# A change to a kernel

A Trainium2 kernel in Tile. Each change is traced through the code before it is run; then its result is given, and at the end why.

## The inputs

From the reference program:

~~~python
kernel_name = 'mk_adj_preln_d4_adj_256_d86bb6'
~~~

The reference program's inputs, by name, type and shape:

~~~text
x: float32 [128, 64, 256]
adj: float32 [64, 64]
L0_gnn_W1: float32 [512, 256]
L0_gnn_b1: float32 [512]
L0_gnn_g1: float32 [512]
L0_gnn_be1: float32 [512]
L0_gnn_W2: float32 [256, 512]
L0_gnn_b2: float32 [256]
L0_gnn_g2: float32 [256]
L0_gnn_be2: float32 [256]
L1_gnn_Wg0: float32 [256, 256]
L1_gnn_bg0: float32 [256]
L1_gnn_Wg1: float32 [256, 256]
L1_gnn_bg1: float32 [256]
L1_gnn_Wih: float32 [4, 1024, 256]
L1_gnn_Whh: float32 [4, 1024, 256]
L1_gnn_bih: float32 [4, 1024]
L1_gnn_bhh: float32 [4, 1024]
L2_gnn_Wqkv: float32 [256, 768]
L2_gnn_Wo: float32 [256, 256]
L3_gnn_W: float32 [256, 768]
~~~

## The kernel

This version passes the check below. Parts that the changes do not touch are left out, as marked.

~~~python
from contextlib import ExitStack
import concourse.bass as bass
import concourse.tile as tile
from concourse import mybir
from concourse.masks import make_identity
from concourse._compat import with_exitstack
F32 = mybir.dt.float32
AF = mybir.ActivationFunctionType
OP = mybir.AluOpType
AX = mybir.AxisListType
P = 128
EPS = 1e-5
# ... lines 13 to 36 left out
):
    nc = tc.nc
    B, T, D = x.shape
    H0 = w1t.shape[1]
    KD = D // P
    KH = H0 // P
    G = 4 * D
    KG = G // P
    SKIP = wih_t.shape[0]
    HEADS = 4
    HD = D // HEADS
    CH = 512
    NJ = CH // P
    NB = CH // T
    NCH = B * T // CH
    SUP = 2
    Q = P // 32
    assert 2 * T == P and D == 2 * P and HD * 2 == P and NCH % SUP == 0
    xr = x.rearrange("b t d -> (b t) d").rearrange("(c j p) d -> c p j d", j=NJ, p=P)
    outr = out.rearrange("b t d -> (b t) d").rearrange("(c j p) d -> c p j d", j=NJ, p=P)
    const = ctx.enter_context(tc.tile_pool(name="const", bufs=1))
    res = ctx.enter_context(tc.tile_pool(name="res", bufs=1))
    small = ctx.enter_context(tc.tile_pool(name="small", bufs=4))
    def pool(name, bufs, side="left"):
        stack = ExitStack()
        return stack.enter_context(tc.tile_pool(name=name, bufs=bufs, side=side,
                                                reuse_waits="tile")), stack.close
    psum = []
    def banks_of(stage, **tags):
        if psum:
            psum.pop()[2]()
        stack = ExitStack()
        psum.append((stack.enter_context(tc.tile_pool(name=stage, bufs=1, space=bass.MemoryType.PSUM,
                                                      reuse_waits="tile")), tags, stack.close))
    def bank(name, tag="ps"):
        return psum[0][0].tile([P, CH], F32, tag=tag, name=name, bufs=psum[0][1][tag])
# ... lines 73 to 77 left out
    def rsqrt(dst, src, eps):
        nc.gpsimd.tensor_scalar(dst, src, eps, None, op0=OP.add)
        nc.gpsimd.tensor_tensor(dst, dst, mhalf[:, : dst.shape[1]], OP.pow)
# ... lines 81 to 85 left out
    mask2 = const.tile([P, T], F32, name="mask2")
    mask3 = const.tile([P, 2 * T], F32, name="mask3")
    bn1_sb = const.tile([P, 3, KH], F32, name="bn1_sb")
    bn2_sb = const.tile([P, 3, KD], F32, name="bn2_sb")
    def degrees(setup, others):
# ... lines 91 to 94 left out
        nc.vector.tensor_reduce(deg, once, AX.X, OP.add)
# ... lines 96 to 98 left out
    def normalized(setup, an, dinv):
        rows = setup.tile([P, P], F32, name="rows")
        nc.vector.tensor_scalar(rows, an, dinv, None, op0=OP.mult)
        pt = bank("pt_ahat")
        nc.tensor.transpose(pt[:, :P], rows, ident)
        return pt
    def masks(setup):
# ... lines 106 to 110 left out
        for e in range(2):
            r = slice(e * T, (e + 1) * T)
            nc.vector.tensor_copy(mask2[r, :], causal[r, r])
            for i in range(2):
                nc.vector.tensor_scalar(mask3[r, i * T : (i + 1) * T], adj_bd[r, r], 0.0, NEG,
                                        op0=OP.is_equal, op1=OP.mult)
    def keep_busy(n, name):
        ps = bank(f"idle_{name}")
        for i in range(n):
            nc.tensor.transpose(ps[:, :P], ident, ident)
    def ln_stats(src, name, tiles=range(NJ)):
# ... lines 122 to 124 left out
        for i, j in enumerate(tiles):
            nc.vector.bn_stats(st[:, i, :], src[:, j, :])
# ... lines 127 to 130 left out
    def ln_moments(src, name, tiles):
# ... lines 132 to 134 left out
        for i, j in enumerate(tiles):
            nc.vector.bn_stats(st[:, i, :], src[:, j, :])
# ... lines 137 to 141 left out
    def ln_apply(dst, src, mv, rstd, name, tiles=range(NJ), by_pool=False):
# ... lines 143 to 149 left out
        for i, j in enumerate(tiles):
            nc.scalar.activation(dst[:, j, :], src[:, j, :], AF.Relu, bias=nmr[:, i : i + 1],
                                 scale=rstd[:, i : i + 1])
    def apply_halves(dst, src, stats, name):
# ... lines 154 to 156 left out
        for j in range(NJ):
            nc.scalar.activation(dst[:, j, :], src[:, j, :], AF.Relu, bias=nmr[:, j : j + 1],
# ... lines 159 to 161 left out
    def half(r):
        return slice(r * T, (r + 1) * T)
    def aggregate(src, mat, name):
        banks = [bank(f"agg{e}_{name}").rearrange("p (k j t) -> p k j t", j=NJ, t=T) for e in range(2)]
        for j in range(NJ):
            for k in range(KD):
                for i in range(2):
                    for e in range(2):
                        f = slice(k * P + i * T, k * P + (i + 1) * T)
                        nc.tensor.matmul(banks[e][half(i), k, j, :], src[half(e), j, f],
                                         mat[half(e), half(e)], start=True, stop=True)
        return [ps.rearrange("p k j t -> p (k j) t") for ps in banks]
    def to_channels(dst, src, name):
        for k in range(KD):
            ps = bank(f"tc{k}_{name}")
            pv = ps.rearrange("p (a r h n) -> p h r a n", a=Q, r=2, h=2)
            for j in range(NJ):
                nc.tensor.transpose(pv[:, j // 2, j % 2], src[:, j, k * P : (k + 1) * P], ident)
# ... lines 180 to 183 left out
    def to_tokens(src, name):
        banks = [bank(f"at{h}_{name}") for h in range(NJ // 2)]
        for j in range(NJ):
            for k in range(KD):
                f = j % 2 * D + k * P
                nc.tensor.transpose(banks[j // 2][:, f : f + P], src(k, j), ident)
        return banks
    dram = ctx.enter_context(tc.tile_pool(name="dram", bufs=4, space=bass.MemoryType.DRAM))
    def put(mid, name, tag="far", bufs=12):
        far = dram.tile([P, Q, CH * KD // Q], F32, tag=tag, name=f"far_{name}", bufs=bufs)
        nc.sync.dma_start(far, mid)
        return far
    def get(dst, far):
        src = far.rearrange("(a t) b n -> b t a n", a=Q)
        for b in range(Q):
            nc.sync.dma_start(dst[b * 32 : (b + 1) * 32], src[b])
    def reorder(dst, far, pairs):
        for i in range(2):
            for e in range(2):
                q = 2 * i + e if pairs else 2 * e + i
                v = far.rearrange("(x y n) (z r) d -> x y n z (r d)", x=2, y=2, r=2)
# ... lines 205 to 214 left out
    def add_squares(dst, base, src):
        for h in range(2):
            q = slice(h * Q // 2, (h + 1) * Q // 2)
            def part(a):
                return a.rearrange("p j (k q c) -> p q (j k) c", k=KD, q=Q)[:, q]
            nc.vector.tensor_add(part(dst), part(base), src[:, q].rearrange("p q (n c) -> p q n c", c=32))
    def bn_steps(stats, bn, pool, name, biased):
        n = stats.shape[1]
# ... lines 223 to 225 left out
        for m in range(n):
# ... lines 227 to 235 left out
            if not biased:
                nc.vector.scalar_tensor_tensor(sh[:, one], bn[:, 0, one], sc[:, one], sh[:, one],
                                               op0=OP.mult, op1=OP.add)
            yield sc, sh
    def differences(engine, dst, b11, b12, b21, b22, third=None):
# ... lines 241 to 245 left out
    GATES = (0, 2, 3, 1)
# ... lines 247 to 272 left out
    def apply0(c, *tiles):
# ... lines 274 to 278 left out
        for j in tiles:
            nc.scalar.activation(hs[c][:, j, :], xts[c][:, j, :], AF.Relu, bias=nmr[:, j : j + 1],
                                 scale=rstd[:, j : j + 1])
    def aggregate0(c, by_both=True):
        aggs[c] = l0.tile([P, KD, CH], F32, tag="agg", name=f"agg_{c}")
        dst = aggs[c].rearrange("p k (j e t) -> p e (k j) t", e=2, t=T)
        for e, ps in enumerate(aggregate(hs.pop(c), ahat_t, f"a{c}")):
# ... lines 286 to 297 left out
    def block1(c, m, agg):
        ps = bank(f"z1_{c}_{m}")
# ... lines 300 to 303 left out
    class Seven1:
        def __init__(self, c):
            self.c, self.banks = c, {}
            agg = aggs.pop(c)
            b = {(k, j): agg[:, k, halves2[j]] for k in range(KD) for j in range(2)}
            t = l0b.tile([P, KH, CH], F32, tag="h1", name=f"t1_{c}").rearrange("p k n -> p (k n)")
            n = CH // 2
            self.z = t[:, 4 * n : 6 * n]
            t = [t[:, i * n : (i + 1) * n] for i in range(4)]
            self.sums = differences(nc.gpsimd, t, b[0, 0], b[0, 1], b[1, 0], b[1, 1])
            self.at = {1: b[0, 0], 2: b[1, 0], 3: b[1, 1], 4: t[3], 5: t[0], 6: t[1], 7: t[2]}
        def product(self, kind, tag):
            first = tag not in self.banks
            if first:
                self.banks[tag] = bank(f"{tag}1_{self.c}")
            for i in range(2):
                if kind in (1, 2, 4):
                    m, k = {1: (0, 0), 2: (0, 1), 4: (1, 1)}[kind]
                    w = w1_sb[:, k, (2 * m + i) * P : (2 * m + i + 1) * P]
                else:
                    w = w1_sums[:, {5: 0, 6: 1, 7: 2, 3: 3}[kind], i * P : (i + 1) * P]
                nc.tensor.matmul(self.banks[tag][:, i * CH // 2 : (i + 1) * CH // 2], w, self.at[kind],
                                 start=first and not i, stop=True, skip_group_check=True)
        def part(self, m, j):
# ... lines 328 to 330 left out
        def copy(self, m, j, tag):
            nc.scalar.copy(self.part(m, j), self.ps(tag))
        def add(self, m, j, tag):
            nc.vector.tensor_add(self.part(m, j), self.part(m, j), self.ps(tag))
        def c11(self):
            nc.gpsimd.tensor_tensor(self.part(0, 0), self.part(0, 0),
                                    self.z.rearrange("p (i n) -> p i n", i=2), OP.add)
    def relu2(c, k):
        nc.scalar.activation(h1[c][:, k, :], z1[c][k], AF.Relu, bias=sh1[:, k : k + 1],
                             scale=sc1[:, k : k + 1])
    def product2(chunks, by_block):
        banks = {(c, m): bank(f"z2_{c}_{m}") for c in chunks for m in range(KD)}
# ... lines 343 to 353 left out
    class Seven2:
        def __init__(self, c):
            self.c, self.banks = c, {}
            self.b = {(k, j): a[:, :, halves2[j]] for k, a in enumerate(z1whole[c]) for j in range(2)}
        def relu(self, *ks):
            for k in ks:
                one = slice(k, k + 1)
                nc.scalar.activation(z1[self.c][k], z1[self.c][k], AF.Relu, bias=sh1[:, one],
                                     scale=sc1[:, one])
        def begin(self):
# ... lines 364 to 367 left out
            self.at = {1: b[0, 0], 2: b[1, 0], 3: b[1, 1], 4: t[3], 5: t[0], 6: t[1], 7: t[2]}
        def product(self, kind, tag):
            first = tag not in self.banks
            if first:
                self.banks[tag] = bank(f"{tag}2_{self.c}")[:, : CH // 2]
            for k in range(KH // 2):
                if kind in (1, 2, 4):
                    m, i = {1: (0, 0), 2: (0, 1), 4: (1, 1)}[kind]
                    w = w2_sb[:, i * KH // 2 + k, m * P : (m + 1) * P]
                else:
                    w = w2_sums[:, {5: 0, 6: 1, 7: 2, 3: 3}[kind], k, :]
                right = self.at[kind] if hasattr(self, "at") else self.b[{1: (0, 0), 2: (1, 0)}[kind]]
                nc.tensor.matmul(self.banks[tag], w, right[:, k, :], start=first and not k, stop=True,
                                 skip_group_check=True)
        def part(self, m, j):
            return z2[self.c][:, m, halves2[j]]
        def copy(self, m, j, tag):
            nc.scalar.copy(self.part(m, j), self.banks[tag])
        def add(self, m, j, tag):
            nc.vector.tensor_add(self.part(m, j), self.part(m, j), self.banks[tag])
        def stats(self, m):
            nc.vector.bn_stats(st2[:, m, self.c, :], z2[self.c][:, m, :])
    with tc.manual_schedule(engines={mybir.EngineType.PE, mybir.EngineType.DVE,
                                     mybir.EngineType.Activation, mybir.EngineType.Pool,
                                     mybir.EngineType.SP}):
        for e in range(2):
            r = slice(e * T, (e + 1) * T)
# ... lines 395 to 406 left out
        nc.vector.tensor_scalar(others, ident, -1.0, 1.0, op0=OP.mult, op1=OP.add)
# ... lines 408 to 450 left out
    def sums_of(dst, a):
        return [lambda d=d, u=u, v=v, op=op: nc.gpsimd.tensor_tensor(dst[:, d], u, v, op)
                for d, u, v, op in ((0, a[:, 0, 1], a[:, 1, 1], OP.add),
# ... lines 454 to 456 left out
    with tc.manual_schedule(engines={mybir.EngineType.PE, mybir.EngineType.DVE,
# ... lines 458 to 462 left out
        for _ in range(NJ):
# ... lines 464 to 484 left out
        for c in range(2, NCH - 1):
# ... lines 486 to 491 left out
            a.product(2, "Z")
# ... lines 493 to 495 left out
            if z:
                z.product(7, "X")
                z.add(1, 1, "X")
# ... lines 499 to 501 left out
            a.product(1, "X")
# ... lines 503 to 507 left out
            a.product(5, "Y")
# ... lines 509 to 512 left out
            if z:
                z.product(4, "X")
# ... lines 515 to 521 left out
            a.product(6, "X")
            a.copy(0, 1, "X")
            apply0(c + 2, 3)
            a.product(3, "Y")
            a.add(0, 1, "Y")
# ... lines 527 to 529 left out
        for m in range(KH):
            if not m:
                a.product(7, "X")
                a.add(1, 1, "X")
                stats1(c - 1, 0, 1)
            if m == 1:
                a.product(4, "X")
# ... lines 537 to 554 left out
    with tc.manual_schedule(engines={mybir.EngineType.PE}):
        banks = product2([0, 1], True)
# ... lines 557 to 570 left out
        def weight_transposes(blocks):
            for f in blocks:
                ps = bank(f"wt_{f}")
# ... lines 574 to 577 left out
        products_far = dram.tile([P, KD, 2 * D], F32, tag="wqv", name="wqv_far", bufs=1)
        def weight_products():
            products_sb = stage.tile([P, 16, P], F32, tag="ws", name="ws_p", bufs=2)[:, : 4 * KD]
            products_sb = products_sb.rearrange("p (k c) f -> p k (c f)", k=KD)
            products = [products_sb[:, :, i * D : (i + 1) * D] for i in range(2)]
            for m in range(KD):
                ps = bank(f"c1_{m}")
# ... lines 585 to 588 left out
            for a in range(KD):
                for dst, lhs, rhs in ((products[0], 0, wt[:, KD : 2 * KD, :]),
                                      (products[1], 2 * KD, wo_sb)):
                    ps = bank(f"wp_{a}_{lhs}")
# ... lines 593 to 596 left out
            nc.scalar.dma_start(products_far, products_sb)
            ps = bank("c2")
            for k in range(KD):
                nc.tensor.matmul(ps[:, :D], c1[:, k, :], wg1_st[:, k, :], start=(k == 0),
                                 stop=(k == KD - 1))
            return ps
        def weight_sums(p, q):
            w = stage.tile([P, 16, P], F32, tag="ws", name=f"ws_{p}_{q}", bufs=2)
            for i, src in enumerate((wih_t, whh_t)):
                nc.sync.dma_start(
                    w[:, 8 * i : 8 * i + 4, :].rearrange("p (k c) f -> p k (c f)", k=KD),
                    src[p - 1].rearrange("(k p) f -> p k f", p=P)[:, :, q * D : (q + 1) * D])
            yield
            v = w.rearrange("p (i b) f -> p i b f", i=2)
# ... lines 611 to 619 stand in the diff
    tc.no_sync_barrier()
    with tc.manual_schedule(engines={mybir.EngineType.PE, mybir.EngineType.DVE,
                                     mybir.EngineType.Activation, mybir.EngineType.Pool}):
        sevens = {c: Seven2(c) for c in range(2, NCH - 1)}
        sevens[2].relu(2, 3, 0, 1)
        for c in range(2, NCH - 1):
            a, b, z = sevens[c], sevens.get(c + 1), sevens.get(c - 1)
            weights = weight_sums(*wanted.pop(0)) if wanted else None
            if weights:
                next(weights)
            a.product(2, "Z")
            if c == 2:
                a.begin()
                for f in a.sums:
# ... lines 634 to 638 left out
            if z:
                z.product(7, "X")
                z.add(1, 1, "X")
            if b:
                b.relu(1)
            a.product(1, "X")
# ... lines 645 to 647 left out
            a.product(5, "Y")
# ... lines 649 to 651 left out
            a.add(0, 0, "Z")
# ... lines 653 to 655 left out
            if z:
                z.product(4, "X")
# ... lines 658 to 664 left out
            a.product(6, "X")
# ... lines 666 to 674 left out
            a.product(3, "Y")
            a.add(0, 1, "Y")
# ... lines 677 to 682 left out
        a.product(7, "X")
        a.add(1, 1, "X")
        a.stats(0)
        weight_transposes(range(2, 3 * KD))
        a.product(4, "X")
# ... lines 688 to 692 left out
        banks = product2([c], False)
# ... lines 694 to 703 left out
    w1, close_w1 = pool("w1", 1)
    l1, close_l1 = pool("l1", 2)
    l1r, close_l1r = pool("l1r", 2, "right")
    wg0_sb = w1.tile([P, KD, D], F32, name="wg0_sb")
    wg1_sb = w1.tile([P, KD, D], F32, name="wg1_sb")
    nc.sync.dma_start(wg0_sb, wg0.rearrange("(k p) f -> p k f", p=P))
    nc.sync.dma_start(wg1_sb, wg1.rearrange("(k p) f -> p k f", p=P))
    bias = const.tile([P, SKIP, KG], F32, name="bias")
    bias2 = const.tile([P, SKIP, KG], F32, name="bias2")
    nc.sync.dma_start(bias, bih)
    nc.sync.dma_start(bias2, bhh)
    wih1 = w1.tile([P, 3, 7, P], F32, name="wih1")
    def load_single():
        rest = l1.tile([P, KD, CH], F32, tag="cell", name="wih1_rest", bufs=1)[:, 0, : 3 * P]
        rest = rest.rearrange("p (g f) -> p g f", g=3)
        for g, q in enumerate(GATES[:3]):
            raw = wih_t[0].rearrange("(k p) (q f) -> p k q f", p=P, f=D)[:, :, q]
            nc.sync.dma_start(wih1[:, g, 0], raw[:, 0, :P])
            nc.sync.dma_start(rest[:, g], raw[:, 0, P:])
            nc.sync.dma_start(wih1[:, g, 1:3], raw[:, 1].rearrange("p (c f) -> p c f", c=KD))
        yield
        w = wih1.rearrange("p g s f -> p s g f")
        for dst, a, b, op in ((3, rest, w[:, 2], OP.add), (4, w[:, 3], w[:, 0], OP.subtract),
                              (5, w[:, 0], rest, OP.subtract), (6, w[:, 1], w[:, 4], OP.subtract)):
            nc.gpsimd.tensor_tensor(w[:, dst], a, b, op)
        yield
    coming = [(p, q) for _ in range(NCH // SUP) for p in range(2, SKIP + 1) for q in GATES]
    wsets = {}
# ... lines 732 to 738 stand in the diff
        one = slice(m, m + 1)
        if c == 0 and not m or c == 1:
            nc.scalar.activation(y[:, m, :], z2[c][:, m, :], AF.Identity, bias=sh2[:, one],
                                 scale=sc2[:, one])
        else:
            nc.vector.tensor_scalar(y[:, m, :], z2[c][:, m, :], sc2[:, one], sh2[:, one],
                                    op0=OP.mult, op1=OP.add)
    def conv_tile(c):
        t = l1.tile([P, KD * CH], F32, tag="cv", name=f"cv_{c}", bufs=2)
        return t.rearrange("p (k n) -> p k n", k=KD), t.rearrange("p (j d) -> p j d", d=D)
    def by_batch(agg):
        return agg.rearrange("p k (j e t) -> p e (k j) t", e=2, t=T)
    def product_v(c, agg):
        banks = [bank(f"v1_{c}_{m}") for m in range(KD)]
# ... lines 753 to 762 left out
    def product_u(c, v):
        banks = [bank(f"u1_{c}_{t}").rearrange("p (j d) -> p j d", d=D) for t in range(NJ // 2)]
# ... lines 765 to 769 left out
    def biased(u, banks):
        for t, ps in enumerate(banks):
# ... lines 772 to 776 left out
    def first_convolutions(c):
# ... lines 778 to 782 left out
        banks = to_tokens(lambda k, j: y[:, k, j * P : (j + 1) * P], f"b{c}")
# ... lines 784 to 786 left out
        for i, ps in enumerate(banks):
# ... lines 788 to 792 left out
        for i, part in enumerate(parts):
            ln_apply(h, xs[c], *stats[i], f"b{c}{i}", part)
            yield
        for e, ps in enumerate(aggregate(h, adjt_bd, f"b{c}")):
# ... lines 797 to 806 left out
        for e, ps in enumerate(aggregate(h, adjt_bd, f"c{c}")):
            to_hT(c, e, ps)
        yield
    def convolutions(c):
# ... lines 811 to 818 left out
        far = put(mid, f"y{c}")
        dst = y.rearrange("p k (q n) -> p (k q) n", q=2)
        get(dst, far)
# ... lines 822 to 829 left out
        banks = aggregate(h, adjt_bd, f"b{c}")
        yield
        for e, ps in enumerate(banks):
            nc.vector.tensor_copy(by_batch(y)[:, e], ps)
        yield
        banks = product_v(c, y)
        yield
        bounded(y, banks)
        yield
        banks = product_u(c, y)
        yield
        biased(h, banks)
        yield
        banks = aggregate(h, adjt_bd, f"c{c}")
        yield
# ... lines 845 to 851 stand in the diff
        inner = nb // 2 if odd else nb
        def tokens(k, s, j):
            v = hv[:, k, s : s + (nw - 1) * p + 1 : p, :]
            if odd:
                return v[:, :, j * inner : (j + 1) * inner]
            return v[:, j * nw // 2 : (j + 1) * nw // 2, :]
        return nw, nb, inner, tokens
# ... lines 859 to 871 stand in the diff
        bs = bias[:, p - 1, :]
        odd = nw % 2
        def cols(s):
            return slice(s, s + (nw - 1) * p + 1, p)
        def folded(t):
            return t.rearrange("p (a b) -> p a b", b=inner)
        def columns_of(t):
            return t.rearrange("p (j a b) -> p j a b", j=2, b=inner)
        def natural(t):
            if odd:
                return t.rearrange("p a (j b) -> p j a b", j=2)
            return t.rearrange("p (j a) b -> p j a b", j=2)
        gates = l1.tile([P, 4, KD, CH], F32, tag="gates", name=f"gates_{name}", bufs=1)
        cells = l1.tile([P, KD, CH], F32, tag="cell", name=f"cell_{name}", bufs=1)
        hn = l1.tile([P, KD, CH], F32, tag="hs", name=f"hs_{name}", bufs=1)
        hd = l1.tile([P, 4, CH // 2], F32, tag="hd", name=f"hd_{name}", bufs=1)
        def gate(q, c, part=slice(0, n)):
            return gates[:, q, c, part]
        def act(q, c, part, src):
            nc.scalar.activation(gate(q, c, part), src, AF.Tanh if q == 2 else AF.Sigmoid,
                                 bias=bs[:, q * KD + c : q * KD + c + 1])
        halves = [slice(0, m), slice(m, n)]
        every = slice(0, n)
        def new_state(s, c, part, engine=nc.vector):
            if s < p - 1:
                nc.vector.tensor_mul(hn[:, c, part], gate(3, c, part), gate(2, c, part))
            elif part == every:
                nc.vector.tensor_mul(natural(hv[:, c, cols(s), :]), columns_of(gate(3, c)),
                                     columns_of(gate(2, c)))
            else:
                j = halves.index(part)
                engine.tensor_tensor(tokens(c, s, j), folded(gate(3, c, part)),
                                     folded(gate(2, c, part)), OP.mult)
        b = {(k, j): hn[:, k, halves[j]] for k in range(KD) for j in range(2)}
# ... lines 906 to 939 stand in the diff
            def __init__(self, q, s):
                self.q, self.s = q, s
                self.banks, self.of = {}, {1: "x", 6: "x", 7: "x", 4: "x", 5: "y", 2: "z", 3: "z"}
            def psum(self, kind):
                return self.banks[self.of[kind]][:, m:n] if kind == 3 else self.banks[self.of[kind]][:, :m]
            def product(self, kind, parts="xh"):
                tag = self.of[kind]
                for part in parts:
                    first = tag not in self.banks
                    if first:
                        self.banks[tag] = bank(f"{tag}{self.q}_{name}_{self.s}", tag)
                    i = "xh".index(part)
                    nc.tensor.matmul(folded(self.psum(kind)), wsets[p, self.q][:, BLOCKS[kind][i], :],
                                     (ox[self.s] if part == "x" else oh)[kind], start=first,
                                     stop=(part == "h"), skip_group_check=True)
            def copy(self, kind):
                nc.scalar.copy(gate(self.q, kind // 5, halves[kind // 5]), self.psum(kind))
            def add(self, dst, a, kind):
                nc.vector.tensor_add(gate(self.q, *dst), gate(self.q, *a), self.psum(kind))
            def c11(self):
                self.add((0, halves[0]), (0, halves[0]), 2)
            def u4(self):
                self.add((0, halves[1]), (1, halves[1]), 6)
            def c12(self):
                self.add((0, halves[1]), (0, halves[1]), 3)
            def c22(self):
                self.add((1, halves[1]), (1, halves[1]), 7)
            def act(self, part):
                if part == 0:
                    act(self.q, 0, every, gate(self.q, 0))
                elif part == 1:
                    act(self.q, 1, halves[1], gate(self.q, 1, halves[1]))
                else:
                    act(self.q, 1, halves[0], self.psum(4))
        def each(us, *fs):
            for f in fs:
                for u in us:
                    f(u)
        def pe(kind, parts="xh"):
            return lambda u: u.product(kind, parts)
# ... lines 980 to 986 stand in the diff
            B = [Unit(q, s) for q in (1, 3)]
            if not last:
                ox[s + 1] = operands_x(p, hv, name, s + 1)
            each(A, pe(5, "h"), do("copy", 5), pe(1), do("copy", 1), pe(3, "h"), pe(6, "x"), pe(6, "h"),
                 pe(2, "h"), do("u4"), do("c11"), do("c12"))
            each(B, pe(5), do("copy", 5))
            each(A, do("act", 0), pe(7), do("c22"), do("act", 1))
            each(B[:1], pe(3), pe(2))
            each(A, pe(4), do("act", 2))
            if last:
                load_sets(2)
            nc.gpsimd.tensor_mul(gates[:, 0, :, :n], gates[:, 0, :, :n], gates[:, 2, :, :n])
            each(B[1:], pe(3), pe(2))
            each(B, pe(1), do("copy", 1))
            yield
            each(B, pe(6))
            A = [] if last else [Unit(q, s + 1) for q in (0, 2)]
            each(A, pe(5, "x"))
            def cell(c, part):
                nc.vector.tensor_mul(cells[:, c, part], cells[:, c, part], gate(1, c, part))
                nc.vector.tensor_add(cells[:, c, part], cells[:, c, part], gate(0, c, part))
                nc.scalar.activation(gate(2, c, part), cells[:, c, part], AF.Tanh)
            if last:
                each(B[:1], do("u4"), do("c11"), pe(7))
                each(B[1:], do("u4"), pe(7))
                each(B[:1], do("c22"), do("c12"), do("act", 0))
                each(B[1:], do("c22"), do("c11"), do("c12"), do("act", 0))
                cell(0, every)
            else:
                for u in B:
                    each([u], do("u4"), do("c11"), do("c12"), do("act", 0))
                cell(0, every)
                each(B, pe(7), do("c22"))
            each(B, do("act", 1))
            each(A[:1], pe(3, "x"), pe(2, "x"))
            new_state(s, 0, every)
            if not last:
                dh[0]()
            each(A[1:], pe(3, "x"), pe(2, "x"))
            each(B, pe(4))
            B[0].act(2)
            cell(1, halves[1])
            B[1].act(2)
            cell(1, halves[0])
            new_state(s, 1, halves[1])
            if not last:
                dh[1]()
            new_state(s, 1, halves[0], nc.gpsimd if follows and last else nc.vector)
            if last:
                load_sets(2)
                ending()
            else:
                dh[2]()
            yield
    def residual(c, hT):
# ... lines 1042 to 1047 left out
                    hT[:, k, :].rearrange("p (h t i j e) -> p i e j h t", h=Q // 2, i=SUP, j=NJ,
                                          e=2)[:, i, e])
        far = put(mid, f"h{c}")
        yield
        dst = hT[:, i, :].rearrange("p (q n) -> p q n", q=Q)
        get(dst, far)
        yield
        add_squares(xs[c], xs[c], dst)
        yield
    KINDS1 = {1: 0, 2: 1, 4: 2, 5: 3, 6: 4, 7: 5, 3: 6}
    def blocks(sc, hv):
        def tokens(k, j):
            if sc:
                return hv[:, k, j * T // 2 : (j + 1) * T // 2, :].rearrange("p t b -> p (t b)")
# ... lines 1062 to 1073 stand in the diff
            f()
        return t
    def single(b, name, t, ending):
        m = CH
        wide = b[0, 0].shape[1:]
        gates = l1.tile([P, 4, KD, CH], F32, tag="gates", name=f"gates_{name}", bufs=1)
        cells = l1.tile([P, KD, CH], F32, tag="cell", name=f"cell_{name}", bufs=1)
        more = l1.tile([P, KD, CH], F32, tag="hs", name=f"hs_{name}", bufs=1)
        bs = bias[:, 0, :]
        def folded(a):
            return a.rearrange("p (a b) -> p a b", b=wide[1]) if len(wide) > 1 else a
        def at(g, c, j):
            return (more if j else cells)[:, c, :m] if g == 2 else gates[:, 2 * g + j, c, :m]
        right = {1: b[0, 0], 2: b[1, 0], 3: b[1, 1]}
        ys, xs_ = [[bank(f"{n}_{name}_{g}", tag) for g, tag in enumerate(tags)]
                   for n, tags in (("y1", "yyz"), ("x1", "zxx"))]
        def ps(g, kind):
            return (ys if kind in (2, 5, 3) else xs_)[g][:, :m]
        def product(kind):
            for g in range(3):
                nc.tensor.matmul(folded(ps(g, kind)), wih1[:, g, KINDS1[kind], :], right[kind],
                                 start=kind in (2, 5, 1), stop=True, skip_group_check=True)
        def act(g, c, j, src=None):
            q = GATES[g]
            nc.scalar.activation(at(g, c, j), at(g, c, j) if src is None else src,
                                 AF.Tanh if q == 2 else AF.Sigmoid,
                                 bias=bs[:, q * KD + c : q * KD + c + 1])
        def cell(engine, c, j):
            engine.tensor_tensor(at(0, c, j), at(0, c, j), at(1, c, j), OP.mult)
        def tanh(c, j):
            nc.scalar.activation(at(0, c, j), at(0, c, j), AF.Tanh)
        def state(c, j):
            nc.vector.tensor_mul(b[c, j], folded(at(2, c, j)), folded(at(0, c, j)))
        def copy(dst, kind):
            for g in range(3):
                nc.scalar.copy(at(g, *dst), ps(g, kind))
        def add(dst, kind):
            for g in range(3):
                nc.vector.tensor_add(at(g, *dst), at(g, *dst), ps(g, kind))
        product(2)
# ... lines 1114 to 1119 left out
        product(1)
        add((0, 0), 1)
# ... lines 1122 to 1126 left out
        product(5)
        copy((1, 1), 5)
        tanh(0, 0)
        product(6)
# ... lines 1131 to 1133 left out
        product(3)
        add((0, 1), 3)
# ... lines 1136 to 1138 left out
        product(7)
        add((1, 1), 7)
# ... lines 1141 to 1147 left out
        product(4)
        act(0, 1, 0, ps(0, 4))
        tanh(1, 1)
        act(1, 1, 0, ps(1, 4))
        act(2, 1, 0, ps(2, 4))
        cell(nc.vector, 1, 0)
        tanh(1, 0)
        state(1, 1)
        state(1, 0)
        ending()
        yield
    operands = {}
    def lstms(sc, hT):
        hv = hT.rearrange("p k (t b) -> p k t b", t=T)
# ... lines 1162 to 1168 stand in the diff
        yield from single(blocks(sc, hv), names[1], operands.pop(1, None), lambda: ending(1))
        for p in range(2, SKIP + 1):
            yield from lstm(p, hv, names[p], p == SKIP and sc < NCH // SUP - 1, operands.pop(p),
                            lambda: ending(p))
    def new_hT(sc):
        hTs[sc] = l1r.tile([P, KD, SUP * CH], F32, tag="hT", name=f"hT_{sc}")
    st, steps = {}, {}
    def step(f):
        steps[f.__name__] = f
    def norm(c, l):
        st[c, "n" + l] = ln_stats(xs[c], f"n{l}_{c}")
    def apply(c, l, h):
        st[c, "h" + l] = h
# ... lines 1182 to 1186 left out
    def to_pairs(c):
        far = put(xs[c], f"n{c}")
        yield
        reorder(xs[c], far, True)
# ... lines 1191 to 1215 left out
    with tc.manual_schedule(engines={mybir.EngineType.PE, mybir.EngineType.DVE, mybir.EngineType.Pool,
                                     mybir.EngineType.SP}):
        new_hT(0)
        early = l1.tile([P, 4, KD, CH], F32, tag="gates", name="early", bufs=1)
        convs = {c: (convolutions if c >= SUP else first_convolutions)(c) for c in range(NCH)}
        aheads = {c: ahead(c) for c in range(NCH - SUP)}
        for n, i in enumerate(START):
            if n == 5:
                nc.vector.tensor_add(c2, c2_ps[:, :D], bg1_sb)
                nc.vector.tensor_add(bias, bias, bias2)
            for at, fill, name in ((6, 16, "d"), (9, 6, "e"), (10, 6, "f")):
                if n == at:
# ... lines 1228 to 1237 left out
    with tc.manual_schedule(engines={mybir.EngineType.PE, mybir.EngineType.DVE, mybir.EngineType.Pool,
                                     mybir.EngineType.Activation, mybir.EngineType.SP}):
        last = NCH // SUP - 1
        for sc in range(last + 1):
# ... lines 1242 to 1264 left out
            for n, _ in enumerate(lstms(sc, hTs[sc])):
# ... lines 1266 to 1284 left out
    def project_v(dst, hT, w, first, name, pairs=range(NJ // 2)):
        for t in pairs:
            ps = bank(f"v_{name}_{t}").rearrange("p (j d) -> p j d", d=D)
# ... lines 1288 to 1293 left out
    def project_t(m, hT, w, name):
        ps = bank(f"p{m}_{name}")
# ... lines 1296 to 1299 left out
    def shifted(s, n, name):
        mx = small.tile([P, n], F32, tag=f"mx{n}", name=f"mx_{name}")
        nc.vector.tensor_reduce(mx, s, AX.X, OP.max)
        nc.gpsimd.tensor_tensor(s, s, mx[:, :, None].to_broadcast([P, n, T]), OP.subtract)
    def sums(s, n, name):
        sm = small.tile([P, n], F32, tag=f"sm{n}", name=f"sm_{name}")
        nc.vector.tensor_reduce(sm, s, AX.X, OP.add)
        return sm
    def divided(s, sm, n, name):
        rs = small.tile([P, n], F32, tag=f"rs{n}", name=f"rs_{name}")
        nc.vector.reciprocal(rs, sm)
        nc.vector.tensor_mul(s, s, rs[:, :, None].to_broadcast([P, n, T]))
    def transposed(dst, src, n, name):
        for b in range(0, n, NJ):
            w = min(n - b, NJ)
            ps = bank(f"tr_{name}_{b}")
            for i in range(w):
                nc.tensor.transpose(
                    ps[:, i * P : (i + 1) * P],
                    src[:, 2 * (b + i) : 2 * (b + i) + 2, :].rearrange("p r t -> p (r t)"), ident)
            d = dst[:, b : b + w, :].rearrange("p j n -> p (j n)")
            nc.scalar.copy(d, ps[:, : w * P])
    def columns(j, e):
        b = (j // 2 * 2 + e) * 2 + j % 2
        return slice(b * T, (b + 1) * T)
# ... lines 1325 to 1352 left out
    def score2(c):
        q, hT = st.pop((c, "q2")), st[c, "hT2"]
        ps = bank(f"s2_{c}")[:, : NJ * T].rearrange("p (j t) -> p j t", t=T)
# ... lines 1356 to 1360 left out
        st[c, "s2"] = s = l2.tile([P, NJ, T], F32, tag="s2", name=f"s2_{c}")
        nc.vector.scalar_tensor_tensor(s, ps, float(D) ** -0.5,
                                       mask2[:, None, :].to_broadcast([P, NJ, T]),
                                       op0=OP.mult, op1=OP.add)
# ... lines 1365 to 1377 left out
    def out2(c):
        att, v = st.pop((c, "att2")), st.pop((c, "v2"))
        ps = [bank(f"o2_{c}_{r}").rearrange("p (h d) -> p h d", d=D) for r in range(2)]
        for h in range(2):
            for a in range(Q):
                for r in range(2):
                    q = slice(a % 2 * T + h * 32, a % 2 * T + (h + 1) * 32)
# ... lines 1385 to 1389 left out
    def keep(c):
        st[c, "far"] = put(xs[c], f"x{c}")
    @step
    def back(c):
        st[c, "x"] = x = l2.tile([P, NJ, D], F32, tag="x", name=f"x_{c}")
        reorder(x, st.pop((c, "far")), False)
# ... lines 1396 to 1409 left out
        ps = project_t(KD * k + m, st[c, "hT3"], w3_sb, f"{'qk'[k]}3_{c}")
# ... lines 1411 to 1418 left out
    def ring_places():
        pool = l3[0]
        l3.append(pool.tile([P, 2, 4, P], F32, tag="ws", name="ws3", bufs=1))
        a = w3_sb[:, :, : 2 * D].rearrange("p k (i m f) -> p k m i f", i=2, m=KD)
        d = l3[1].rearrange("p i s f -> p s i f")
        for dst, x, y, op in ((0, a[:, 0, 1], a[:, 1, 1], OP.add), (1, d[:, 0], a[:, 0, 0], OP.subtract),
# ... lines 1425 to 1436 left out
    def seven(c, kind, tag):
        first = (c, tag) not in st
        if first:
            st[c, tag] = bank(f"{tag}7_{c}")
        for i in range(2):
            m, k = {1: (0, 0), 2: (0, 1), 4: (1, 1)}.get(kind, (0, 0))
            w = (w3_sb[:, k, i * D + m * P : i * D + (m + 1) * P] if kind in (1, 2, 4) else
                 l3[1][:, i, {5: 0, 6: 1, 7: 2, 3: 3}[kind], :])
            nc.tensor.matmul(
                st[c, tag][:, i * CH // 2 : (i + 1) * CH // 2].rearrange("p (a n) -> p a n", n=P), w,
                st[c, "o7"][kind], start=first and not i, stop=True, skip_group_check=True)
# ... lines 1448 to 1498 left out
    def scores(c):
        q, kk = st.pop((c, "q3")), st.pop((c, "k3"))
        st[c, "s3"] = s = l2.tile([P, NJ * HEADS, T], F32, tag="s3", name=f"s3_{c}")
        sv = s.rearrange("p (t m r j) k -> p r (t m) (j k)", m=KD, r=2, j=2)
        ps = [bank(f"s3_{c}_{r}").rearrange("p (t m j k) -> p t m j k", m=KD, j=2, k=T)
# ... lines 1504 to 1512 left out
    def masked(sv, ps):
        nc.vector.scalar_tensor_tensor(sv, ps, float(HD) ** -0.5,
                                       mask3[:, None, :].to_broadcast([P, ps.shape[1], 2 * T]),
                                       op0=OP.mult, op1=OP.add)
    @step
    def score3(c):
        s, sv, ps = scores(c)
# ... lines 1520 to 1550 left out
    def out3(c):
        att, v = st.pop((c, "att3")), st.pop((c, "v3"))
        ps = [bank(f"o3_{c}_{r}").rearrange("p (t d) -> p t d", d=D) for r in range(2)]
# ... lines 1554 to 1557 left out
    def store(c):
        o = l2.tile([P, NJ, D], F32, tag="o", name=f"o_{c}")
        for r, ps in enumerate(st.pop((c, "o3"))):
# ... lines 1561 to 1570 left out
    def halves(f):
# ... lines 1572 to 1581 left out
    @halves
# ... lines 1583 to 1585 left out
    @halves
    def sum3(c, t):
        st[c, "sm3", t] = sums(st[c, "s3", t], N3, f"3{t}_{c}")
    @halves
    def divide3(c, t):
        divided(st[c, "s3", t], st[c, "sm3", t], N3, f"3{t}_{c}")
    @halves
    def turn3(c, t):
        if not t:
            st[c, "att3"] = l2.tile([P, NJ // 2 * HEADS, P], F32, tag="att3", name=f"att3_{c}")
        ps = bank(f"tr_3{t}_{c}")
# ... lines 1597 to 1605 left out
    @halves
    def out3(c, t):
        att, v = st[c, "att3"], st[c, "v3"]
        st[c, "o3", t] = [bank(f"o3_{c}_{t}_{r}")[:, :D] for r in range(2)]
        products3(st[c, "o3", t], att, v, t)
    @halves
# ... lines 1612 to 1661 left out
    psum.pop()[2]()
def kernel(**inputs):
# ... lines 1664 to 1669 left out
    device = {
        "x": a["x"],
        "adj": a["adj"],
        "adj_t": a["adj"].T,
        "w1t": a["L0_gnn_W1"].T,
        "w2t": a["L0_gnn_W2"].T,
# ... lines 1676 to 1691 left out
    for name, v in device.items():
        v = np.ascontiguousarray(v)
        arrays[f"in_{name}_dram"] = v
        args.append(nc.dram_tensor(f"in_{name}_dram", v.shape, mybir.dt.from_np(v.dtype),
                                   kind="ExternalInput").ap())
    args.append(nc.dram_tensor("out_dram", a["x"].shape, F32, kind="ExternalOutput").ap())
# ... lines 1698 to 1701 left out
~~~

## The check

Each version is built for the chip and then run in the instruction-level simulator with its race detector on. The run must end, and the outputs must be finite and agree with the reference within bounds. A version can fail by a data race, a semaphore race, a deadlock, NaN or inf, wrong values, a read of memory that it has not written, or a refusal by the build. The simulator fills memory that was never written with NaN and refuses most reads of bytes that still belong to an earlier tile. Tile gives a tile its slot at its first write; tiles of one tag take their slots in the order in which the code first writes them, while other ready work may be reordered; a deadlock over slots is found when the kernel is built.

## Change 1, to the kernel above

~~~diff
--- before.py
+++ after.py
@@ -611,9 +611,9 @@
             for dst, a, b, op in ((4, 1, 3, OP.add), (5, 4, 0, OP.subtract), (6, 0, 1, OP.subtract),
                                   (7, 2, 5, OP.subtract)):
                 nc.gpsimd.tensor_tensor(v[:, :, dst], v[:, :, a], v[:, :, b], op)
-            far = dram.tile([P, 15, P], F32, tag=f"ws{p}{q}", name=f"wfar_{p}_{q}", bufs=1)
-            nc.sync.dma_start(far[:, :9], w[:, :9])
-            nc.sync.dma_start(far[:, 9:], w[:, 10:])
+            far = dram.tile([P, 14, P], F32, tag=f"ws{p}{q}", name=f"wfar_{p}_{q}", bufs=1)
+            for at, n, src in ((0, 1, 0), (1, 7, 2), (8, 6, 10)):
+                nc.sync.dma_start(far[:, at : at + n], w[:, src : src + n])
             wfar[p, q] = far
             yield
         wanted = [(p, q) for p in range(2, SKIP + 1) for q in GATES]
@@ -732,7 +732,7 @@
     def load_sets(n):
         for _ in range(min(n, len(coming))):
             p, q = coming.pop(0)
-            wsets[p, q] = w1.tile([P, 15, P], F32, tag="wset", name=f"wset_{p}_{q}", bufs=6)
+            wsets[p, q] = w1.tile([P, 14, P], F32, tag="wset", name=f"wset_{p}_{q}", bufs=6)
             nc.sync.dma_start(wsets[p, q], wfar[p, q])
     hTs = {}
     def scaled(y, c, m):
@@ -845,7 +845,7 @@
         for e, ps in enumerate(banks):
             to_hT(c, e, ps)
             yield
-    BLOCKS = {1: (0, 8), 2: (2, 9), 3: (7, 14), 4: (3, 10), 5: (4, 11), 6: (5, 12), 7: (6, 13)}
+    BLOCKS = {1: (0, 7), 2: (1, 8), 3: (6, 13), 4: (2, 9), 5: (3, 10), 6: (4, 11), 7: (5, 12)}
     def columns_x(p, hv):
         nw, nb = hv.shape[2] // p, hv.shape[3]
         odd = nw % 2
@@ -859,13 +859,13 @@
     def operands_x(p, hv, name, s):
         nw, nb, inner, tokens = columns_x(p, hv)
         m = nw * nb // 2
-        t = l1.tile([P, 7 * (T // 3) * NB], F32, tag="xd", name=f"xd_{name}_{s}", bufs=2)
+        t = l1.tile([P, 2 * CH], F32, tag="xd", name=f"xd_{name}_{s}", bufs=3)
         t = [t[:, i * m : (i + 1) * m].rearrange("p (a b) -> p a b", b=inner) for i in range(4)]
         b = {(k, j): tokens(k, s, j) for k in range(KD) for j in range(2)}
         for f in differences(nc.gpsimd, t, b[0, 0], b[0, 1], b[1, 0], b[1, 1]):
             f()
         return {5: t[0], 6: t[1], 7: t[2], 4: t[3], 1: b[0, 0], 2: b[1, 0], 3: b[1, 1]}
-    def lstm(p, hv, name, follows, x1, ending):
+    def lstm(p, hv, name, follows, ox, ending):
         nw, nb, inner, tokens = columns_x(p, hv)
         n = nb * nw
         m = n // 2
@@ -906,34 +906,42 @@
         dh = differences(nc.vector, [hd[:, i, :m] for i in range(4)], b[0, 0], b[0, 1], b[1, 0], b[1, 1])
         oh = {i: folded(a) for i, a in {1: b[0, 0], 2: b[1, 0], 3: b[1, 1], 4: hd[:, 3, :m],
                                         5: hd[:, 0, :m], 6: hd[:, 1, :m], 7: hd[:, 2, :m]}.items()}
-        ox = {1: x1}
-        banks = {(q, c): bank(f"g{q}_{name}_{c}", tag) for q, tag in ((0, "y"), (2, "z"), (3, "x"))
-                 for c in range(KD)}
-        def first_acts(*qs):
-            for q in qs:
-                for c in range(KD):
-                    nc.scalar.activation(
-                        columns_of(gate(q, c)),
-                        natural(banks[q, c][:, :n].rearrange("p (w b) -> p w b", b=nb)),
-                        AF.Tanh if q == 2 else AF.Sigmoid, bias=bs[:, q * KD + c : q * KD + c + 1])
         def first_cell(c):
             nc.vector.tensor_mul(cells[:, c, :n], gate(0, c), gate(2, c))
             nc.scalar.activation(gate(2, c), cells[:, c, :n], AF.Tanh)
-        products = [(q, c, k) for k in range(KD) for q in GATES[:3] for c in range(KD)]
-        for at, (q, c, k) in enumerate(products):
-            if at == 6:
-                yield
-            nc.tensor.matmul(
-                banks[q, c][:, :n].rearrange("p (w b) -> p w b", b=nb), wsets[p, q][:, 2 * k + c, :],
-                hv[:, k, : (nw - 1) * p + 1 : p, :], start=(k == 0), stop=(k == KD - 1))
-        first_acts(0, 2)
+        class First:
+            def __init__(self, q, tags):
+                self.q, self.ps = q, [bank(f"{t}{q}_{name}_{i}", t) for i, t in enumerate(tags)]
+            def psum(self, kind):
+                return self.ps[kind in (2, 3)][:, m:n] if kind in (5, 3) else self.ps[kind in (2, 3)][:, :m]
+            def product(self, kind):
+                nc.tensor.matmul(folded(self.psum(kind)), wsets[p, self.q][:, BLOCKS[kind][0], :], ox[0][kind],
+                                 start=kind in (1, 3), stop=True, skip_group_check=True)
+            def copy(self, c, j, kind):
+                nc.scalar.copy(gate(self.q, c, halves[j]), self.psum(kind))
+            def add(self, dst, a, kind):
+                nc.vector.tensor_add(gate(self.q, dst[0], halves[dst[1]]),
+                                     gate(self.q, a[0], halves[a[1]]), self.psum(kind))
+        firsts = [First(q, tags) for q, tags in ((0, "yz"), (2, "yz"), (3, "xx"))]
+        def all_first(kind, *fs):
+            for u in firsts:
+                u.product(kind)
+                for f in fs:
+                    f(u)
+        all_first(1, lambda u: u.copy(0, 0, 1))
+        all_first(5, lambda u: u.copy(1, 1, 5))
+        yield
+        all_first(3)
+        all_first(2, lambda u: u.add((0, 0), (0, 0), 2))
+        all_first(6, lambda u: u.add((0, 1), (1, 1), 6), lambda u: u.add((0, 1), (0, 1), 3),
+                  lambda u: act(u.q, 0, every, gate(u.q, 0)))
         first_cell(0)
-        first_acts(3)
+        all_first(7, lambda u: u.add((1, 1), (1, 1), 7), lambda u: act(u.q, 1, halves[1], gate(u.q, 1, halves[1])))
+        new_state(0, 0, every)
+        dh[0]()
+        all_first(4, lambda u: act(u.q, 1, halves[0], u.psum(4)))
         first_cell(1)
-        for c in range(KD):
-            new_state(0, c, every)
-            if not c:
-                dh[0]()
+        new_state(0, 1, every)
         dh[1]()
         dh[2]()
         class Unit:
@@ -980,7 +988,7 @@
         def do(f, *a):
             return lambda u: getattr(u, f)(*a)
         A = [Unit(q, 1) for q in (0, 2)]
-        each(A, pe(5, "x"), pe(3, "x"), pe(2, "x"))
+        each(A, pe(3, "x"), pe(2, "x"), pe(5, "x"))
         yield
         for s in range(1, p):
             last = s == p - 1
@@ -1062,12 +1070,10 @@
             return hv[:, k, :, j * NB : (j + 1) * NB]
         return {(k, j): tokens(k, j) for k in range(KD) for j in range(2)}
     def block_sums(b, name):
-        t = []
+        t, wide = [], b[0, 0].shape[1:]
         for i in range(2):
-            part = l1.tile([P, 7 * (T // 3) * NB], F32, tag="xd", name=f"xd_{name}_{i}", bufs=2)
-            for a in range(0, 2 * CH, CH):
-                v = part[:, a : a + CH]
-                wide = b[0, 0].shape[1:]
+            part = l1.tile([P, 2 * CH], F32, tag="xd", name=f"xd_{name}_{i}", bufs=3)
+            for v in (part[:, :CH], part[:, CH:]):
                 t.append(v.rearrange("p (a b) -> p a b", b=wide[1]) if len(wide) > 1 else v)
         a = b[0, 0], b[0, 1], b[1, 0], b[1, 1]
         for f in differences(nc.vector, t, *a)[:1] + differences(nc.gpsimd, t, *a)[1:]:
@@ -1162,7 +1168,7 @@
         names = [f"{sc}_{p}" for p in range(SKIP + 1)]
         def ending(p):
             if p < SKIP:
-                operands[p + 1] = operands_x(p + 1, hv, names[p + 1], 1)
+                operands[p + 1] = {s: operands_x(p + 1, hv, names[p + 1], s) for s in range(2)}
             elif sc < NCH // SUP - 1:
                 nxt = hTs[sc + 1].rearrange("p k (t b) -> p k t b", t=T)
                 operands[1] = block_sums(blocks(sc + 1, nxt), f"{sc + 1}_1")
~~~

### Trace

1. Hunks in order:
   - `weight_sums` writes a 14-block `far` in three DMAs instead of 15 blocks in two.
   - `load_sets` makes `wset` 14 blocks wide, tag "wset", 6 slots.
   - `BLOCKS` is renumbered.
   - `operands_x` makes an "xd" tile of 2*CH columns with 3 slots; `lstm` takes `ox` in place of `x1`.
   - The first step of `lstm` becomes a seven-product class `First` on PSUM tags x, y, z.
   - The opening products of unit pair A are reordered.
   - `block_sums` uses the new xd shape.
   - `ending` stores operands for s = 0 and s = 1.

2. Weight blocks. Each side of `w` has 8 blocks: 0..3 are raw (k,c), and 4..7 are sums. The DMAs `(0, 1, 0), (1, 7, 2), (8, 6, 10)` put w0 in far 0, w2..w8 in far 1..7 and w10..w15 in far 8..13. All 14 blocks are written, and w1 and w9 are dropped.
   - Old BLOCKS meant 1:(w0,w8), 2:(w2,w10), 3:(w7,w15), 4:(w3,w11), 5:(w4,w12), 6:(w5,w13), 7:(w6,w14).
   - The new map gives 1:(0,7)=w0,w8; 2:(1,8)=w2,w10; 3:(6,13)=w7,w15; 4:(2,9)=w3,w11; 5:(3,10)=w4,w12; 6:(4,11)=w5,w13; 7:(5,12)=w6,w14. All seven are equal.
   - The printed readers of raw block 1 in `wsets` were the old `wsets[p, q][:, 2 * k + c, :]` matmuls, which are removed.

3. Space. T=64, NB=8. Old xd was 7*21*8 = 1176 columns, 4704 B, times 2 = 9408 B. New is 1024 columns, 4096 B, times 3 = 12288 B, so +2880 B. The wset tile goes from 7680 to 7168 B, times 6, so -3072 B. Pools w1 and l1 are open together, so the net is -192 B.
   Does xd hold its views? For p=2, nw=32, nb=16, n=512, m=256 and 4m=1024: exact fit. For p=3, nw=21, n=336, m=168 and 4m=672. `block_sums` takes two 512-column parts per tile, which also fits.

4. Is the first-step algebra right? `First.psum` puts kinds 1, 6, 7, 4 in ps[0][:, :m], 5 in ps[0][:, m:n], 2 in ps[1][:, :m] and 3 in ps[1][:, m:n].
   - gate(0,h0) = P1, then + P2, which is C11.
   - gate(1,h1) = P5. gate(0,h1) = P5 + (P1+P6), then + P3, which is C12.
   - gate(1,h1) += P1+P6+P7, which is C22. `u.psum(4)` holds P1+P6+P7+P4, which is C21.
   These match `u4`, `c11`, `c12`, `c22` and `act(2)` of `Unit`. P1 alone must be copied before kind 6 adds to it: `all_first(1, lambda u: u.copy(0, 0, 1))` precedes it, and Tile orders that read and write.

5. Accumulation bits. `start=kind in (1, 3)`. The Trainium skill's PSUM page says a first matmul clears bits over the whole 2 KiB bank on the written quadrants, and a later one without the flag overwrites where the bit is clear. Kind 1 opens ps[0]; kind 5 finds clear bits in m:n and overwrites; 6, 7, 4 add onto :m. Kind 3 opens ps[1] before kind 2, which overwrites :m. No second start falls in an open bank, so 6, 7 and 4 still add onto P1.

6. Shapes and operand rules. `folded(self.psum(kind))` is [P, m/inner, inner]. For even nw, tokens are [P, nw/2, nb] with inner=nb; for p=3, [P, 21, 8] with inner=8. The xd views use the same inner. Free size is at most 256. Each DVE `add` has one SBUF input and one PSUM input, which is legal. The copies and `act` run on ScalarE, which may read PSUM. Pool touches only SBUF.

7. PSUM slots and order. The old code used two tiles each of y, z and x; so does `firsts`: y,y / z,z / x,x. Kind 1 first-writes y(q0), y(q2), x(q3,0); kind 3 first-writes z, z, x(q3,1). Could A's `pe(3, "x")` wait for a z tile still in use? Its last readers are the kind 2 and 3 adds, earlier in code. The y tiles are last read by `all_first(4, ...)`, also earlier. The engines named keep code order and every slot wait points backwards, so no cycle forms. Within each bank, PE, ACT and DVE accesses are dependencies that Tile serialises.
   The x-part of A: kind 3 opens z, kind 2 follows without start, and kind 5 opens y. In A's `of` map 3 and 2 share z, and 5 is alone in y, so the reorder is harmless.

8. Names. `First(0, "yz")` makes "z0_{name}_1", and `Unit(0, 1)` makes the same string; x3 repeats likewise. Is that refused? `coming` repeats each (p, q) once per super-chunk, so "wset_2_0" is already made several times in the passing kernel: `range(2, NCH - 1)` followed by use of its variables needs NCH of at least 4. Repeated names within a pool and tag are accepted there.

9. xd lifetimes. `ending(p)` makes ox[0] and ox[1] for p+1; step 1 makes ox[2] in a third slot; step 2 makes ox[3], reusing ox[0]'s, whose seven products are behind it. After `single`, two block_sums tiles are followed by ox[0] in the third slot and ox[1] in the oldest; `product(4)` has already been issued before `ending()`. At the last step of p, all reads of ox[p-1] come before `ending()`. No tile is read after its slot passes on.

10. Are the s=0 values current? Previously the first products read hv at the start of the next lstm; now Pool sums them in `ending`. In `lstm`, hv is written only by the last step's `new_state(s, ...)`, ahead of `ending()`; in `single`, `state(1, 0)` precedes it. Tile carries the write-to-read edge, so both s=0 and s=1 see final hv. `operands.pop(p)` supplies the dict, and `ox[s + 1] = ...` extends it.

11. First reads of gates. The gates tile is now first written before the yield by ScalarE copies. Its predecessor's last readers are the previous lstm's state multiplications, earlier in code. Column 0 is filled by kinds 1/2 and 5/6/3, column 1 by 5/7 and 4, before `first_cell(c)`. `new_state(0, 0, every)` reads gate(3,0), activated in the kind 6 loop. dh[0] follows hn column 0, and dh[1] and dh[2] follow column 1, as before. Work interleaved at the yield lies in lines left out. The yield count of `lstm` is unchanged.

12. Weighing. No fault was found. The riskiest new access is kind 2 written without start beside P3, closed by `start=kind in (1, 3)` with `all_first(3)` ahead of `all_first(2, ...)`. Next is xd reuse, closed by three slots and backward-pointing releases. The forecast is that the version passes.

Verdict before the run: it passes the check (chance of passing: 88 in 100).

### Result

The version passed the check.

## Why change 1 passed

A near version read memory that it had not written, or went out of bounds:

~~~text
RuntimeError: Attempt to read data for psum tensor z0_0_2_1_3011 (id: 176) accessed memory that's potentially conflicting with
  - y1_0_1_2_2842 (line 72, id: 169)
~~~

From that version to this one:

~~~diff
--- before.py
+++ after.py
@@ -917,5 +917,5 @@
             def product(self, kind):
                 nc.tensor.matmul(folded(self.psum(kind)), wsets[p, self.q][:, BLOCKS[kind][0], :], ox[0][kind],
-                                 start=kind in (1, 2), stop=True, skip_group_check=True)
+                                 start=kind in (1, 3), stop=True, skip_group_check=True)
             def copy(self, c, j, kind):
                 nc.scalar.copy(gate(self.q, c, halves[j]), self.psum(kind))
~~~

The riskiest place is bank ps[1] of each `First`: kind 3 writes columns `m:n`, kind 2 writes `:m`, and `all_first(3)` runs before `all_first(2, ...)`. The line that keeps it right is `start=kind in (1, 3)`.

Kind 3, the first product in the bank, clears its written bits, so its own half is overwritten. Kind 2 then finds clear bits in `:m` and overwrites too. Kind 1 does the same for kind 5 in ps[0], where 6, 7 and 4 add onto P1.

The near version differs only in `start=kind in (1, 2)`. There kind 3 comes first without a start. By the PSUM page of the Trainium skill, such a matmul accumulates wherever an earlier matmul left the bit set.

The message names `z0_0_2_1_3011` against `y1_0_1_2_2842`. The latter is `single`'s third y1 bank, tag "z" in "yyz", and the former is likely ps[1] of `First(0, "yz")`, given the same bank. `Unit(0, 1)` would form the same base name, but it writes later. The message does not name the reading instruction; it is likely the kind 3 matmul, adding onto the old tile's bytes. On a chip the sum would likely take in the earlier tile's values (not run).

The trace in hindsight. The forecast was right. Step 5 decided it: it took both bank openers from `start=kind in (1, 3)` and placed kind 3 ahead of kind 2, and the near run shows the failure when that flag moves. Recounted: xd 9408 to 12288 B, wset down 3072 B, net -192 B; the block map and the seven sums agree. Step 8 rested partly on inference, since it carried repeated names from an SBUF pool to PSUM; the pass settles that. Step 11 left the work interleaved at the yield to unprinted lines, and the pass settles it for the simulator only.

To carry over. When several products share a PSUM bank through column halves, list the matmuls in issue order and check that the first one into each bank carries the start flag and that no later one does while earlier columns still need adding to.
